# A change to a kernel

A Trainium2 kernel in Tile for eight cores. Each change is traced through the code before it is run; then its result is given, and at the end why.

## The inputs

From the reference program:

~~~python
kernel_name = 'mk_adj_preln_d2_adj_r2_cf1ab8'
~~~

The reference program's inputs, by name, type and shape, before any split over the cores:

~~~text
x: bfloat16 [4096, 128]
adj: bfloat16 [4096, 4096]
L0_gnn_W: bfloat16 [128, 128]
L0_gnn_a: bfloat16 [256, 1]
L1_gnn_v_node_feats: bfloat16 [4096, 128]
L1_gnn_uv_W1: bfloat16 [128, 128]
L1_gnn_uv_b1: bfloat16 [128]
L1_gnn_uv_W2: bfloat16 [128, 128]
L1_gnn_uv_b2: bfloat16 [128]
L1_gnn_uv_W3: bfloat16 [128, 128]
L1_gnn_uv_b3: bfloat16 [128]
L1_gnn_vu_W1: bfloat16 [128, 128]
L1_gnn_vu_b1: bfloat16 [128]
L1_gnn_vu_W2: bfloat16 [128, 128]
L1_gnn_vu_b2: bfloat16 [128]
L1_gnn_vu_W3: bfloat16 [128, 128]
L1_gnn_vu_b3: bfloat16 [128]
~~~

## The kernel

This version passes the check below. Lines that stand in the diff are not repeated here, as marked.

~~~python
from concourse import mybir
from concourse.masks import make_identity
BF = mybir.dt.bfloat16
F32 = mybir.dt.float32
I32 = mybir.dt.int32
ALU = mybir.AluOpType
ACT = mybir.ActivationFunctionType
AX = mybir.AxisListType
ET = mybir.EngineType
# ... lines 10 to 16 stand in the diff
def kernel(tc, ins, outs):
    nc = tc.nc
    adj, x, out = ins["adj"], ins["x"], outs[0]
    PE, DVE, SC, PL, SP = nc.tensor, nc.vector, nc.scalar, nc.gpsimd, nc.sync
    with tc.sbuf_pool(name="cst", bufs=1) as cst, tc.sbuf_pool(name="l0", bufs=1) as l0, \
            tc.sbuf_pool(name="rot", bufs=2) as rot:
        ms = tc.manual_schedule()
        ms.__enter__()
        xs = cst.tile([128, 4, 128], BF, name="xs")
        SP.dma_start(out=xs[:], in_=x[:, :].rearrange("(p b) f -> p b f", p=128))
        W = cst.tile([128, 128], BF, name="W")
        SC.dma_start(out=W[:], in_=ins["L0_gnn_W"][:, :])
# ... lines 29 to 52 stand in the diff
        DVE.memset(ones[:], 1.0)
        onesc = cst.tile([128, 1], F32, name="onesc")
        DVE.memset(onesc[:], 1.0)
        warm = cst.tile([1, 128], BF, name="warm")
        SC.activation(warm[:], ones[:], ACT.Exp)
        mhalf = cst.tile([128, 4], F32, name="mhalf")
        DVE.memset(mhalf[:], -0.5)
        ident = cst.tile([128, 128], BF, name="ident")
        make_identity(nc, ident[:])
        ident32 = cst.tile([128, 128], F32, name="ident32")
        PL.tensor_copy(ident32[:], ident[:])
        nident32 = cst.tile([128, 128], F32, name="nident32")
        PL.tensor_scalar(nident32[:], ident[:], -1.0, None, op0=ALU.mult)
        onesr = cst.tile([1, 128], F32, name="onesr")
        PL.memset(onesr[:], 1.0)
        topr = cst.tile([1, 128], F32, name="topr")
        PL.memset(topr[:], TOP)
        AT = [l0.tile([128, 4, 512], BF, name=f"AT{R}") for R in range(8)]
        Mp = [rot.tile([128, 8, 512], BF, name=f"M{R}", tag="M", bufs=4) for R in range(4)]
        M = [Mp[R // 2][:, (R % 2) * 4:(R % 2) * 4 + 4, :] for R in range(8)]
# ... lines 73 to 85 stand in the diff
            mv = rot.tile([128, n, 2], F32, name="mv", tag="mv")
            rs = rot.tile([128, n], F32, name="rs", tag="rs")
            for b in range(n):
                DVE.bn_stats(st[:, b, :], src[:, b, :])
                DVE.bn_aggr(mv[:, b, :], st[:, b, :])
            PL.tensor_scalar(rs[:], mv[:, :, 1], 1e-5, None, op0=ALU.add)
            PL.tensor_tensor(out=rs[:], in0=rs[:], in1=mhalf[:, 0:n], op=ALU.pow)
            return mv, rs
        with tc.psum_pool(name="pe", bufs=1) as pse, tc.psum_pool(name="pt", bufs=4) as pst, \
                tc.psum_pool(name="pm", bufs=2) as psm:
            ep = pse.tile([128, 4, 8], F32, name="ep")
            wu = psm.tile([128, 512], F32, name="wu", tag="wu", bufs=1)
            def warmup(n):
                for i in range(n):
                    PE.matmul(wu[:], zeros[:, 0:128], zeros[:], start=True, stop=True)
            warmup(5)
            PE.matmul(ep[:].rearrange("p b c -> p (b c)"), zeros[:, 0:128], zeros[:, 0:32], start=True, stop=False, skip_group_check=True)
            mv, rs = ln_stats(xs, 4)
            wT_ps = psm.tile([128, 128], BF, name="wTps", tag="m")
            PE.transpose(wT_ps[:], W[:], ident[:])
            wT = l0.tile([128, 128], BF, name="wT")
            SC.copy(wT[:], wT_ps[:])
            w12_ps = psm.tile([128, 2, 128], F32, name="w12ps", tag="m")
            warmup(1)
            for c in range(2):
                PE.matmul(w12_ps[:, c, :], a2[:, c:c + 1].to_broadcast([128, 128]), wT[:], start=True, stop=True)
            warmup(3)
# ... lines 113 to 139 stand in the diff
                    tp = pst.tile([128, 2, 512], BF, name="tp", tag="tp")
                    for tt in range(2):
                        t = t2 * 2 + tt
                        for b in range(4):
# ... lines 144 to 301 stand in the diff
                DVE.tensor_copy(f["c2b"][:], c2[:])
                f["b1s"] = cst.tile([128, 1], F32, name=p + "b1s")
# ... lines 304 to 330 stand in the diff
                    c = rot.tile([128, 4, 512], F32, name="c", tag="M", bufs=4)
                    q = rot.tile([128, 4, 512], F32, name="q", tag="M", bufs=4)
                    DVE.tensor_scalar(c[:], AT[R][:], 0.0, NEG, op0=ALU.is_equal, op1=ALU.mult)
                    for i, op in ((0, ALU.is_gt), (1, ALU.is_lt)):
                        DVE.scalar_tensor_tensor(q[:], AT[R][:], 0.0, e2A[:, R, :, i:i + 1].to_broadcast([128, 4, 512]), op0=op, op1=ALU.mult)
                        DVE.tensor_tensor(out=c[:], in0=c[:], in1=q[:], op=ALU.add)
                    return c, q
                mm = rot.tile([128, 2, 512], F32, name="mm", tag="mm", bufs=1)
                for R in range(8):
                    c, q = score(R)
                    DVE.tensor_reduce(out=q[:, 0, :], in_=c[:].rearrange("p t i -> p i t"), axis=AX.X, op=ALU.max)
                    if R == 0:
                        DVE.tensor_copy(mm[:, 0, :], q[:, 0, :])
                    else:
                        DVE.tensor_tensor(out=mm[:, 0, :], in0=mm[:, 0, :], in1=q[:, 0, :], op=ALU.max)
                mc = rot.tile([128, 4], F32, name="mc", tag="mc", bufs=1)
                ones32 = rot.tile([128, 128], F32, name="ones32", tag="ones32", bufs=1)
                DVE.memset(ones32[:], 1.0)
                for b in range(4):
                    bl = slice(b * 128, (b + 1) * 128)
                    mt = psq.tile([128, 128], F32, name="mt", tag="q")
                    PE.transpose(mt[:], mm[:, 0, bl], ident32[:])
                    DVE.tensor_reduce(out=mc[:, b:b + 1], in_=mt[:], axis=AX.X, op=ALU.max)
                    dg = rot.tile([128, 128], F32, name="dg", tag="dg", bufs=1)
                    DVE.tensor_scalar(dg[:], ident32[:], mc[:, b:b + 1], None, op0=ALU.mult)
# ... lines 356 to 407 stand in the diff
            ov = out[:, :].rearrange("(r p b) f -> p r b f", r=8, p=128)
            for r in range(5):
                p = "uv" if r % 2 == 0 else "vu"
                W1, W2, W3 = (wt[p, i][0] for i in (1, 2, 3))
                f = fw[p]
                X = [psx.tile([128, 128], F32, name=f"X{b}", tag=f"X{b}") for b in range(4)]
                un = [rot.tile([128, 128], BF, name=f"u_{b}", tag=f"un{b}") for b in range(4)]
                seen = [0] * 4
                arrived = set()
                xb, p1, p2 = {}, {}, {}
                for tok in ORDER:
                    if tok[0] != "m":
                        t, b = tok
                        if t not in arrived:
                            arrive(r, t)
                            arrived.add(t)
                        for R in range(8):
                            PE.matmul(X[b][:], uA[r][t][:, R, :], AT[R][:, t, b * 128:(b + 1) * 128],
                                      start=seen[b] == 0, stop=seen[b] == 31)
                            seen[b] += 1
                        if seen[b] == 32:
                            xb[b] = rot.tile([128, 128], BF, name="xb", tag=f"xb{b}")
                            DVE.tensor_copy(xb[b][:], X[b][:])
                        continue
                    _, g, b = tok
                    q = psq.tile([128, 128], F32, name=f"q{g}", tag="q")
                    if g == 1:
                        PE.matmul(q[:], W1[:], xb[b][:], start=True, stop=True)
                        p1[b] = rot.tile([128, 128], BF, name="p1", tag=f"p1{b}")
                        SC.activation(p1[b][:], q[:], ACT.Relu, bias=f["b1s"][:], scale=0.99)
                    elif g == 2:
                        PE.matmul(q[:], f["W12"][:], xb[b][:], start=True, stop=False)
                        PE.matmul(q[:], W2[:], p1[b][:], start=False, stop=True)
                        p2[b] = rot.tile([128, 128], BF, name="p2", tag=f"p2{b}")
                        SC.activation(p2[b][:], q[:], ACT.Relu, bias=f["c2s"][:], scale=0.99)
                    else:
                        PE.matmul(q[:], xb[b][:], f["W123"][:], start=True, stop=False)
                        PE.matmul(q[:], p1[b][:], f["W23"][:], start=False, stop=False)
                        PE.matmul(q[:], p2[b][:], W3[:], start=False, stop=True)
                        z3 = rot.tile([128, 128], F32, name="z3", tag=f"z3{b}")
                        DVE.tensor_tensor(out=z3[:], in0=q[:], in1=f["c3"][:], op=ALU.add)
                        if r < 4:
                            DVE.scalar_tensor_tensor(un[b][:], z3[:], 0.01, z3[:], op0=ALU.mult, op1=ALU.max)
                            send(r + 1, b, un[b])
                        else:
                            DVE.scalar_tensor_tensor(z3[:], z3[:], 0.01, z3[:], op0=ALU.mult, op1=ALU.max)
                            DVE.tensor_tensor(out=un[b][:], in0=z3[:], in1=x1[b][:], op=ALU.add)
                            incs[5, b] = cc.remote_dma_broadcast_einops(oA[b // 2][:, :, b % 2, :], un[b][:], remote_sem=cc.sems[24 + b], repeat="R p f -> S p R f")
            for b in range(4):
                cc.wait_inc(cc.sems[24 + b], incs[5, b], acquire=[oA[b // 2][:, :, b % 2, :]])
            cm.__exit__(None, None, None)
            for g in range(2):
                SP.dma_start(out=ov[:, :, g * 2:g * 2 + 2, :], in_=oA[g][:])
            ms.__exit__(None, None, None)
~~~

## The check

Each version is built for the chip and then run in the instruction-level simulator with its race detector on. The run must end, and the outputs must be finite and agree with the reference within bounds. A version can fail by a data race, a semaphore race, a deadlock, NaN or inf, wrong values, a read of memory that it has not written, or a refusal by the build. The simulator fills memory that was never written with NaN and refuses most reads of bytes that still belong to an earlier tile. Tile gives a tile its slot at its first write; tiles of one tag take their slots in the order in which the code first writes them, while other ready work may be reordered; a deadlock over slots is found when the kernel is built.

## Change 1, to the kernel above

~~~diff
--- before.py
+++ after.py
@@ -10,7 +10,8 @@
 C8 = ("core_a", "core_b", "hbm")
 G8 = [list(range(8))]
 NEG = -9.0e15
-TOP = 68.0
+TOP = 30.0
+HIGH = 68.0
 LOW = -76.0
 def input_shard_spec():
     return {"adj": (C8, None), "x": (C8, None)}
@@ -29,24 +30,24 @@
         a2 = cst.tile([128, 2], BF, name="a2")
         SP.dma_start(out=a2[:], in_=ins["L0_gnn_a"][:, :].rearrange("(c p) o -> p (c o)", p=128))
         av = adj[:, :].rearrange("(p b) j -> p b j", p=128)
-        chunks = []
-        for R in range(8):
-            ch = rot.tile([128, 4, 512], BF, name=f"ch{R}", tag="ch", bufs=4)
-            SP.dma_start(out=ch[:], in_=av[:, :, R * 512:(R + 1) * 512])
-            chunks.append(ch)
+        chunks = [rot.tile([128, 4, 512], BF, name=f"ch{R}", tag="ch", bufs=4) for R in range(4)]
+        def load_chunk(R):
+            SP.dma_start(out=chunks[R][:], in_=av[:, :, R * 512:(R + 1) * 512])
+        for R in range(4):
+            load_chunk(R)
         wt = {}
         for pre in ("uv", "vu"):
             for i in (1, 2, 3):
-                t = cst.tile([128, 128], BF, name=f"{pre}W{i}")
-                SP.dma_start(out=t[:], in_=ins[f"L1_gnn_{pre}_W{i}"][:, :])
-                bsrc = ins[f"L1_gnn_{pre}_b{i}"]
-                if i < 3:
-                    tb = cst.tile([128, 1], BF, name=f"{pre}b{i}")
-                    SP.dma_start(out=tb[:], in_=bsrc[:].rearrange("(p o) -> p o", o=1))
-                else:
-                    tb = cst.tile([1, 128], BF, name=f"{pre}b{i}")
-                    SP.dma_start(out=tb[:], in_=bsrc[:].rearrange("(o f) -> o f", o=1))
-                wt[pre, i] = (t, tb)
+                wt[pre, i] = (cst.tile([128, 128], BF, name=f"{pre}W{i}"),
+                              cst.tile([128, 1] if i < 3 else [1, 128], BF, name=f"{pre}b{i}"))
+        def load_weights():
+            for pre in ("uv", "vu"):
+                for i in (1, 2, 3):
+                    t, tb = wt[pre, i]
+                    PL.memset(t[0:1, 0:1], 0.0)
+                    SP.dma_start(out=t[:], in_=ins[f"L1_gnn_{pre}_W{i}"][:, :])
+                    bsrc = ins[f"L1_gnn_{pre}_b{i}"]
+                    SP.dma_start(out=tb[:], in_=bsrc[:].rearrange("(p o) -> p o", o=1) if i < 3 else bsrc[:].rearrange("(o f) -> o f", o=1))
         zeros = cst.tile([128, 512], BF, name="zeros")
         DVE.memset(zeros[:], 0.0)
         ones = cst.tile([1, 128], BF, name="ones")
@@ -73,13 +74,17 @@
         x1 = [cst.tile([128, 128], F32, name=f"x1_{b}") for b in range(4)]
         hwA = l0.tile([128, 8, 4, 128], BF, name="hwA")
         hws = [l0.tile([128, 4, 128], BF, name=f"hws{R}") for R in range(8)]
-        sA = l0.tile([128, 8, 4, 8], BF, name="sA")
+        sA = l0.tile([128, 8, 4, 2], BF, name="sA")
+        s2A = l0.tile([128, 8, 4, 2], BF, name="s2A")
+        fA = l0.tile([128, 8, 4], F32, name="fA")
+        onesb = cst.tile([128, 1], BF, name="onesb")
+        DVE.memset(onesb[:], 1.0)
         eA = l0.tile([128, 8, 4], F32, name="eA")
-        e2A = l0.tile([128, 8, 4, 4], F32, name="e2A")
+        e2A = l0.tile([128, 8, 4, 2], F32, name="e2A")
         uA = [[l0.tile([128, 8, 128], BF, name=f"uA{r}_{t}") for t in range(4)] for r in range(5)]
         oA = [l0.tile([128, 8, 2, 128], BF, name=f"oA{t}") for t in range(2)]
-        bufs = [sA, hwA, eA, e2A] + [t for row in uA for t in row] + oA
-        cm = tc.collective(replica_groups=G8, shared_outs=[t[:] for t in bufs], sems=28)
+        bufs = [sA, s2A, fA, hwA, eA, e2A] + [t for row in uA for t in row] + oA
+        cm = tc.collective(replica_groups=G8, shared_outs=[t[:] for t in bufs], sems=32)
         cc = cm.__enter__()
         def ln_stats(src, n):
             st = rot.tile([128, n, 6], F32, name="st", tag="st")
@@ -113,27 +118,26 @@
             w12 = l0.tile([128, 2, 128], F32, name="w12")
             SC.copy(w12[:], w12_ps[:])
             r32 = l0.tile([128, 4, 128], F32, name="r32")
-            s_r = l0.tile([128, 4, 2], F32, name="s_r")
             for b in range(4):
                 DVE.tensor_scalar(r32[:, b, :], xs[:, b, :], mv[:, b, 0:1], 0.0, op0=ALU.subtract, op1=ALU.max)
-            for b in range(4):
-                for c in range(2):
+            def scores(c, name):
+                s_r = l0.tile([128, 4], F32, name="sr" + name)
+                for b in range(4):
                     jk = rot.tile([128, 128], F32, name="jk", tag="jk")
                     DVE.tensor_tensor_reduce(out=jk[:], in0=r32[:, b, :], in1=w12[:, c, :], scale=1.0, scalar=0.0,
-                                             op0=ALU.mult, op1=ALU.add, accum_out=s_r[:, b, c:c + 1])
-            s32 = l0.tile([128, 4, 2], F32, name="s32")
-            DVE.tensor_tensor(out=s32[:], in0=s_r[:], in1=rs[:].unsqueeze(2).to_broadcast([128, 4, 2]), op=ALU.mult)
-            sx = l0.tile([128, 4, 8], BF, name="sx")
-            sv = sx[:, :, 0:4].rearrange("p b (c h) -> p b c h", h=2)
-            DVE.memset(sx[:, :, 4:8], 1.0)
-            DVE.tensor_tensor(out=sv[:, :, :, 0], in0=s_r[:], in1=rs[:].unsqueeze(2).to_broadcast([128, 4, 2]), op=ALU.mult)
-            DVE.tensor_tensor(out=sv[:, :, :, 1], in0=s32[:], in1=sv[:, :, :, 0], op=ALU.subtract)
+                                             op0=ALU.mult, op1=ALU.add, accum_out=s_r[:, b:b + 1])
+                sx = l0.tile([128, 4, 2], BF, name="sx" + name)
+                s32 = l0.tile([128, 4], F32, name="s32" + name)
+                DVE.tensor_tensor(out=s32[:], in0=s_r[:], in1=rs[:], op=ALU.mult)
+                DVE.tensor_tensor(out=sx[:, :, 0], in0=s_r[:], in1=rs[:], op=ALU.mult)
+                DVE.tensor_tensor(out=sx[:, :, 1], in0=s32[:], in1=sx[:, :, 0], op=ALU.subtract)
+                return sx
+            sx = scores(0, "1")
             inc = cc.remote_dma_broadcast_einops(sA[:], sx[:], remote_sem=cc.sems[0], repeat="R p b f -> S p R b f")
             cc.wait_inc(cc.sems[0], inc, acquire=[sA[:]])
             h = l0.tile([128, 4, 128], BF, name="h")
             for b in range(4):
                 PL.tensor_scalar(h[:, b, :], r32[:, b, :], rs[:, b:b + 1], None, op0=ALU.mult)
-            Ns = {}
             def trans(R):
                 tps = []
                 for t2 in range(2):
@@ -144,158 +148,112 @@
                             PE.transpose(tp[:, tt, b * 128:(b + 1) * 128], chunks[R][:, b, t:t + 509:4], ident[:])
                     tps.append(tp)
                 SC.copy(AT[R][:, 0:2, :], tps[0][:])
-                if R > 0:
+                if 0 < R < 7:
                     DVE.tensor_copy(AT[R][:, 2:4, :], tps[1][:])
                 else:
                     SC.copy(AT[R][:, 2:4, :], tps[1][:])
                 for t2 in range(2):
                     sl = slice(t2 * 2, t2 * 2 + 2)
-                    DVE.tensor_scalar(M[R][:, sl, :], AT[R][:, sl, :], 0.0, None, op0=ALU.is_gt)
+                    DVE.tensor_scalar(M[R][:, sl, :], tps[t2][:] if R == 7 else AT[R][:, sl, :], 0.0, None, op0=ALU.is_gt)
+                if R < 4:
+                    chunks.append(rot.tile([128, 4, 512], BF, name=f"ch{R + 4}", tag="ch", bufs=4))
+                    if R == 0:
+                        DVE.memset(chunks[4][0:1, 0, 0:2], 0.0)
+                    load_chunk(R + 4)
             def epass(R):
                 for t in range(4):
                     for b in range(4):
                         last = R == 7 and t == 3 and b == 3
-                        PE.matmul(ep[:, b, 0:4], M[R][:, t, b * 128:(b + 1) * 128], sA[:, R, t, 0:4], start=False, stop=last, skip_group_check=True)
+                        PE.matmul(ep[:, b, 0:2], M[R][:, t, b * 128:(b + 1) * 128], sA[:, R, t, :], start=False, stop=last, skip_group_check=True)
             trans(0)
             trans(1)
-            for R in range(2):
-                Ns[R] = rot.tile([128, 4, 512], BF, name="N", tag="N", bufs=4)
-                PL.tensor_scalar(Ns[R][:], AT[R][:], 0.0, None, op0=ALU.is_lt)
             trans(2)
             trans(3)
+            epass(0)
+            epass(1)
             hT_ps = psm.tile([128, 4, 128], BF, name="hTps", tag="m")
             for b in range(4):
                 PE.transpose(hT_ps[:, b, :], h[:, b, :], ident[:])
             hT = l0.tile([128, 4, 128], BF, name="hT")
             SC.copy(hT[:], hT_ps[:])
             trans(4)
-            epass(0)
-            epass(1)
-            trans(5)
+            epass(2)
             hw_ps = psm.tile([128, 4, 128], F32, name="hwps", tag="m")
             for b in range(4):
                 PE.matmul(hw_ps[:, b, :], hT[:, b, :], W[:], start=True, stop=True)
             hw = l0.tile([128, 4, 128], BF, name="hw")
             SC.copy(hw[:], hw_ps[:])
-            epass(2)
+            inc = cc.remote_dma_broadcast_einops(hwA[:], hw[:], remote_sem=cc.sems[1], repeat="R p b f -> S p R b f")
+            cc.wait_inc(cc.sems[1], inc, acquire=[hwA[:]])
             epass(3)
+            trans(5)
             epass(4)
             trans(6)
             epass(5)
-            inc = cc.remote_dma_broadcast_einops(hwA[:], hw[:], remote_sem=cc.sems[1], repeat="R p b f -> S p R b f")
-            cc.wait_inc(cc.sems[1], inc, acquire=[hwA[:]])
             trans(7)
             epass(6)
             epass(7)
-            e0 = l0.tile([128, 4, 2], F32, name="e0")
-            DVE.tensor_reduce(out=e0[:], in_=ep[:, :, 0:4].rearrange("p b (c h) -> p b c h", h=2), axis=AX.X, op=ALU.add)
+            e0 = l0.tile([128, 4], F32, name="e0")
+            DVE.tensor_reduce(out=e0[:], in_=ep[:, :, 0:2], axis=AX.X, op=ALU.add)
             e1 = l0.tile([128, 4], F32, name="e1")
-            DVE.scalar_tensor_tensor(e1[:], e0[:, :, 0], 0.2, e0[:, :, 0], op0=ALU.mult, op1=ALU.max)
+            DVE.scalar_tensor_tensor(e1[:], e0[:], 0.2, e0[:], op0=ALU.mult, op1=ALU.max)
             inc = cc.remote_dma_broadcast_einops(eA[:], e1[:], remote_sem=cc.sems[2], repeat="R p b -> S p R b")
             cc.wait_inc(cc.sems[2], inc, acquire=[eA[:]])
+            load_weights()
         with tc.psum_pool(name="px", bufs=1) as psx, tc.psum_pool(name="pq", bufs=3) as psq:
             fw = {p: {} for p in ("uv", "vu")}
-            def tr(name, src):
-                ps = psq.tile([128, 128], BF, name=name + "ps", tag="q")
-                PE.transpose(ps[:], src[:], ident[:])
-                t = cst.tile([128, 128], BF, name=name)
-                SC.copy(t[:], ps[:])
-                return t
-            def ev_ps(name, lhsT, rhs, shape, scale, dt=BF):
-                ps = psq.tile(shape, F32, name=name + "ps", tag="q")
-                PE.matmul(ps[:], lhsT, rhs, start=True, stop=True)
-                t = cst.tile(shape, dt, name=name)
-                SC.activation(t[:], ps[:], ACT.Copy, scale=scale)
-                return t
-            wu2 = psx.tile([128, 512], F32, name="wu2", tag="X3")
-            def warmup(n):
-                for i in range(n):
-                    PE.matmul(wu2[:], zeros[:, 0:128], zeros[:], start=True, stop=True)
-            epn = psq.tile([128, 4, 8], F32, name="epn", tag="epn", bufs=1)
-            PE.matmul(epn[:].rearrange("p b c -> p (b c)"), zeros[:, 0:128], zeros[:, 0:32], start=True, stop=False, skip_group_check=True)
-            def nmask(R):
-                Ns[R] = rot.tile([128, 4, 512], BF, name="N", tag="N" if R < 4 else "ch", bufs=4)
-                DVE.tensor_scalar(Ns[R][:], AT[R][:], 0.0, None, op0=ALU.is_lt)
-            def epn_mm(R):
-                for t in range(4):
-                    for b in range(4):
-                        last = R == 7 and t == 3 and b == 3
-                        yield lambda t=t, b=b, last=last: PE.matmul(
-                            epn[:, b, 0:5], Ns[R][:, t, b * 128:(b + 1) * 128], sA[:, R, t, 0:5], start=False, stop=last, skip_group_check=True)
-            def epn_pass(R):
-                for f in epn_mm(R):
-                    f()
-            for p in ("uv", "vu"):
-                for i in (1, 2):
-                    fw[p][f"W{i}T"] = tr(f"{p}W{i}T", wt[p, i][0])
-            mx_ps = psq.tile([128, 128], F32, name="mxps", tag="q")
+            mx_ps = psq.tile([128, 128], F32, name="mxps", tag="s", bufs=1)
             PE.matmul(mx_ps[:], onesr[:], topr[:], start=True, stop=False)
-            nmask(2)
-            epn_pass(0)
-            epn_pass(1)
             pmax = l0.tile([128, 1], F32, name="pmax")
-            DVE.tensor_reduce(out=pmax[:], in_=eA[:], axis=AX.XY, op=ALU.max)
+            DVE.tensor_reduce(out=pmax[:], in_=e1[:], axis=AX.X, op=ALU.max)
             PE.matmul(mx_ps[:], pmax[:].to_broadcast([128, 128]), nident32[:], start=False, stop=True)
-            nmask(3)
-            warmup(7)
-            epn_pass(2)
             nsh = l0.tile([128, 1], F32, name="nsh")
             DVE.tensor_reduce(out=nsh[:], in_=mx_ps[:], axis=AX.X, op=ALU.min)
+            G = [psx.tile([128, 132], F32, name=f"G{b}", tag=f"X{b}") for b in range(4)]
+            wu2 = psq.tile([128, 512], F32, name="wu2", tag="q")
+            for i in range(6):
+                PE.matmul(wu2[:], zeros[:, 0:128], zeros[:], start=True, stop=True)
+            for b in range(4):
+                PE.matmul(G[b][:], zeros[:, 0:128], zeros[:, 0:132], start=True, stop=False, skip_group_check=True)
             w32 = l0.tile([128, 8, 4], F32, name="w32")
             SC.activation(w32[:], eA[:], ACT.Exp, bias=nsh[:])
             w = l0.tile([128, 8, 4], BF, name="w")
-            DVE.tensor_copy(w[:], w32[:])
-            for R in range(8):
-                for t in range(4):
-                    if t == 3 or (t == 2 and R % 2):
-                        SC.activation(hws[R][:, t, :], hwA[:, R, t, :], ACT.Copy, scale=w32[:, R, t:t + 1])
-                    else:
-                        eng = PL if t == 1 and R % 2 else DVE
-                        eng.tensor_scalar(hws[R][:, t, :], hwA[:, R, t, :], w32[:, R, t:t + 1], None, op0=ALU.mult)
-            Z = psq.tile([128, 4], F32, name="Z", tag="q")
-            PE.matmul(Z[:], zeros[:, 0:128], zeros[:, 0:4], start=True, stop=False, skip_group_check=True)
-            G = [psx.tile([128, 128], F32, name=f"G{b}", tag=f"X{b}") for b in range(4)]
-            def gpass(b, fill=()):
-                fill, n = list(fill), 0
-                for R in range(8):
-                    for t in range(4):
-                        k = R * 4 + t
-                        PE.matmul(G[b][:], AT[R][:, t, b * 128:(b + 1) * 128], hws[R][:, t, :], start=k == 0, stop=k == 31)
-                        PE.matmul(Z[:, b:b + 1], M[R][:, t, b * 128:(b + 1) * 128], w[:, R, t:t + 1], start=False,
-                                  stop=(k == 31 and b == 3), skip_group_check=True)
-                        while n * 32 < len(fill) * (k + 1):
-                            fill[n]()
-                            n += 1
-            for R in (4, 5, 6, 7):
-                nmask(R)
-            gpass(0)
-            gpass(1, [f for R in (3, 4, 5, 6, 7) for f in epn_mm(R)])
-            en0 = l0.tile([128, 4, 2], F32, name="en0")
-            DVE.tensor_reduce(out=en0[:], in_=epn[:, :, 0:4].rearrange("p b (c h) -> p b c h", h=2), axis=AX.X, op=ALU.add)
-            e2 = l0.tile([128, 4, 4], F32, name="e2")
-            DVE.memset(e2[:, :, 3:4], 0.0)
-            DVE.tensor_copy(e2[:, :, 2:3], epn[:, :, 4:5])
-            en1 = l0.tile([128, 4, 2], F32, name="en1")
-            for c in range(2):
-                DVE.tensor_tensor(out=en1[:, :, c], in0=e0[:, :, c], in1=en0[:, :, 1 - c], op=ALU.add)
-            DVE.scalar_tensor_tensor(e2[:, :, 0:2], en1[:], 0.2, en1[:], op0=ALU.mult, op1=ALU.max)
-            pmin = l0.tile([128, 1], F32, name="pmin")
-            DVE.tensor_reduce(out=pmin[:], in_=eA[:], axis=AX.XY, op=ALU.min)
-            mn_ps = psq.tile([128, 128], F32, name="mnps", tag="q")
-            PE.matmul(mn_ps[:], pmin[:].to_broadcast([128, 128]), ident32[:], start=True, stop=True)
-            emin = l0.tile([128, 1], F32, name="emin")
-            DVE.tensor_reduce(out=emin[:], in_=mn_ps[:], axis=AX.X, op=ALU.min)
-            zf = l0.tile([128, 2], F32, name="zf")
-            DVE.tensor_tensor(out=emin[:], in0=emin[:], in1=nsh[:], op=ALU.add)
-            DVE.tensor_scalar(zf[:, 0:1], emin[:], LOW, None, op0=ALU.is_lt)
-            for p in ("uv", "vu"):
-                W1, W2, W3 = (wt[p, i][0] for i in (1, 2, 3))
+            for k in range(32):
+                R, t = k // 4, k % 4
+                if k == 2:
+                    DVE.tensor_copy(w[:], w32[:])
+                if k % 4 == 1:
+                    SC.activation(hws[R][:, t, :], hwA[:, R, t, :], ACT.Copy, scale=w32[:, R, t:t + 1])
+                else:
+                    eng = PL if k % 8 == 7 else DVE
+                    eng.tensor_scalar(hws[R][:, t, :], hwA[:, R, t, :], w32[:, R, t:t + 1], None, op0=ALU.mult)
+            zf = l0.tile([128, 4], F32, name="zf")
+            ng = l0.tile([128, 8], F32, name="ng")
+            ni = l0.tile([128, 8], F32, name="ni")
+            pm = l0.tile([128, 2], F32, name="pm")
+            def neg_act(R):
+                jn = rot.tile([128, 4, 512], BF, name="jn", tag="jn", bufs=1)
+                SC.activation(jn[:], AT[R][:], ACT.Relu, scale=-1e30, accum_out=ng[:, R:R + 1])
+            def neg_dve(R):
+                DVE.tensor_reduce(out=ni[:, R:R + 1], in_=AT[R][:], axis=AX.XY, op=ALU.min)
+            def ev(name, shape, dt, ps, scale=None):
+                t = cst.tile(shape, dt, name=name)
+                if scale is None:
+                    DVE.tensor_copy(t[:], ps[:])
+                else:
+                    DVE.tensor_scalar(t[:], ps[:], scale, None, op0=ALU.mult)
+                return t
+            def p_tr(p, i):
+                ps = psq.tile([128, 128], BF, name="trps", tag="q")
+                PE.transpose(ps[:], wt[p, i][0][:], ident[:])
+                fw[p][f"W{i}T"] = ev(f"{p}W{i}T", [128, 128], BF, ps)
+            def p_mm(p, key, lhsT, rhs, shape, dt=BF):
+                ps = psq.tile(shape, F32, name="mmps", tag="q")
+                PE.matmul(ps[:], lhsT, rhs, start=True, stop=True)
+                fw[p][key] = ev(p + key, shape, dt, ps, 0.01)
+            def p_c2(p):
                 f = fw[p]
-                f["W12"] = ev_ps(p + "W12", f["W1T"][:], W2[:], [128, 128], 0.01)
-                f["W23"] = ev_ps(p + "W23", f["W2T"][:], W3[:], [128, 128], 0.01)
-                f["c2a"] = ev_ps(p + "c2a", W2[:], wt[p, 1][1][:], [128, 1], 0.01, F32)
-            for p in ("uv", "vu"):
-                f = fw[p]
+                p_mm(p, "c2a", wt[p, 2][0][:], wt[p, 1][1][:], [128, 1], F32)
                 c2 = cst.tile([128, 1], F32, name=p + "c2")
                 DVE.tensor_tensor(out=c2[:], in0=f["c2a"][:], in1=wt[p, 2][1][:], op=ALU.add)
                 f["c2b"] = cst.tile([128, 1], BF, name=p + "c2b")
@@ -304,27 +262,131 @@
                 DVE.tensor_scalar(f["b1s"][:], wt[p, 1][1][:], 0.99, None, op0=ALU.mult)
                 f["c2s"] = cst.tile([128, 1], F32, name=p + "c2s")
                 DVE.tensor_scalar(f["c2s"][:], c2[:], 0.99, None, op0=ALU.mult)
-            DVE.tensor_reduce(out=zf[:, 1:2], in_=e2[:, :, 2], axis=AX.X, op=ALU.max)
-            gpass(2)
-            fl_ps = psq.tile([1, 2], F32, name="flps", tag="q")
-            PE.matmul(fl_ps[:], onesc[:], zf[:], start=True, stop=True)
-            fl32 = l0.tile([1, 1], F32, name="fl32")
-            DVE.tensor_reduce(out=fl32[:], in_=fl_ps[:], axis=AX.X, op=ALU.max)
-            flag = l0.tile([1, 1], I32, name="flag")
-            DVE.tensor_scalar(flag[:], fl32[:], 0.0, None, op0=ALU.is_gt)
-            for p in ("uv", "vu"):
-                W3 = wt[p, 3][0]
+            def p_c3(p):
                 f = fw[p]
-                f["W123"] = ev_ps(p + "W123", f["W1T"][:], f["W23"][:], [128, 128], 0.01)
-                c3a = ev_ps(p + "c3a", f["c2b"][:].to_broadcast([128, 128]), W3[:], [128, 128], 0.01, F32)
+                p_mm(p, "c3a", f["c2b"][:].to_broadcast([128, 128]), wt[p, 3][0][:], [128, 128], F32)
                 b3_ps = psq.tile([128, 128], F32, name="b3ps", tag="q")
                 PE.matmul(b3_ps[:], ones[:], wt[p, 3][1][:], start=True, stop=True)
                 f["c3"] = cst.tile([128, 128], F32, name=p + "c3")
-                DVE.tensor_tensor(out=f["c3"][:], in0=b3_ps[:], in1=c3a[:], op=ALU.add)
-            gpass(3)
-            rZ = l0.tile([128, 4], F32, name="rZ")
+                DVE.tensor_tensor(out=f["c3"][:], in0=b3_ps[:], in1=f["c3a"][:], op=ALU.add)
+            prep = [lambda p=p, i=i: p_tr(p, i) for p in ("uv", "vu") for i in (1, 2)]
+            for p in ("uv", "vu"):
+                prep.append(lambda p=p: p_mm(p, "W12", fw[p]["W1T"][:], wt[p, 2][0][:], [128, 128]))
+                prep.append(lambda p=p: p_mm(p, "W23", fw[p]["W2T"][:], wt[p, 3][0][:], [128, 128]))
+                prep.append(lambda p=p: p_c2(p))
+            for p in ("uv", "vu"):
+                prep.append(lambda p=p: p_mm(p, "W123", fw[p]["W1T"][:], fw[p]["W23"][:], [128, 128]))
+                prep.append(lambda p=p: p_c3(p))
+            incs = {}
+            def send(r, b, src):
+                incs[r, b] = cc.remote_dma_broadcast_einops(uA[r][b][:], src[:], remote_sem=cc.sems[4 + 4 * r + b], repeat="R p f -> S p R f")
+            def arrive(r, b):
+                cc.wait_inc(cc.sems[4 + 4 * r + b], incs[r, b], acquire=[uA[r][b][:]])
+            def tail(b, tag):
+                rz = rot.tile([128, 1], F32, name="rz", tag="rz")
+                mv = rot.tile([128, 2], F32, name="mvt", tag="mvt")
+                st = rot.tile([128, 6], F32, name="stt", tag="stt")
+                rst = rot.tile([128, 1], F32, name="rst", tag="rst")
+                rl = rot.tile([128, 128], F32, name="rl", tag="rl")
+                u = rot.tile([128, 128], BF, name="u0", tag=f"{tag}{b}")
+                DVE.tensor_scalar(rz[:], G[b][:, 128:129], 1e-37, None, op0=ALU.max)
+                DVE.reciprocal(rz[:], rz[:])
+                DVE.scalar_tensor_tensor(x1[b][:], G[b][:, 0:128], rz[:], xs[:, b, :], op0=ALU.mult, op1=ALU.add)
+                DVE.bn_stats(st[:], x1[b][:])
+                DVE.bn_aggr(mv[:], st[:])
+                DVE.tensor_scalar(rst[:], mv[:, 1:2], 1e-5, None, op0=ALU.add)
+                PL.tensor_tensor(out=rst[:], in0=rst[:], in1=mhalf[:, 0:1], op=ALU.pow)
+                DVE.tensor_scalar(rl[:], x1[b][:], mv[:, 0:1], 0.0, op0=ALU.subtract, op1=ALU.max)
+                DVE.tensor_scalar(u[:], rl[:], rst[:], None, op0=ALU.mult)
+                return u
+            gi, zq, step = 0, [], 0
+            def gmm(k, b):
+                R, t = k // 4, k % 4
+                bl = slice(b * 128, (b + 1) * 128)
+                PE.matmul(G[b][:, 0:128], AT[R][:, t, bl], hws[R][:, t, :], start=False, stop=k == 31, skip_group_check=True)
+                zq.append((k, b))
+            def zmm(n):
+                while zq and n > 0:
+                    n -= 1
+                    k, b = zq.pop(0)
+                    R, t = k // 4, k % 4
+                    PE.matmul(G[b][:, 128:129], M[R][:, t, b * 128:(b + 1) * 128], w[:, R, t:t + 1], start=False, stop=k == 31, skip_group_check=True)
+            neg_act(0)
+            for k in range(16):
+                for b in range(4):
+                    gmm(k, b)
+                    if k >= 6:
+                        zmm(1)
+                if k >= 4 and prep:
+                    prep.pop(0)()
+                if k in (5, 8, 11, 14):
+                    neg_act(1 + (k - 5) // 3)
+            while prep:
+                prep.pop(0)()
+            for R in (5, 6, 7):
+                neg_dve(R)
+            DVE.tensor_reduce(out=pm[:, 0:1], in_=eA[:], axis=AX.XY, op=ALU.max)
+            DVE.tensor_reduce(out=pm[:, 1:2], in_=eA[:], axis=AX.XY, op=ALU.min)
+            DVE.tensor_scalar(zf[:, 0:1], pm[:, 0:1], nsh[:], HIGH, op0=ALU.add, op1=ALU.is_gt)
+            DVE.tensor_scalar(zf[:, 1:2], pm[:, 1:2], nsh[:], LOW, op0=ALU.add, op1=ALU.is_lt)
+            nb = l0.tile([128, 1], F32, name="nb")
+            DVE.tensor_reduce(out=nb[:], in_=ni[:, 5:8], axis=AX.X, op=ALU.min)
+            DVE.tensor_scalar(zf[:, 2:3], nb[:], 0.0, None, op0=ALU.is_lt)
+            zq.sort(key=lambda v: v[1])
+            for b in range(4):
+                old = [v for v in zq if v[1] == b]
+                for k in range(16, 32):
+                    gmm(k, b)
+                    mine = [v for v in zq if v[1] == b]
+                    rest = [v for v in zq if v[1] != b]
+                    zq[:] = mine
+                    zmm(2)
+                    zq[:] = zq + rest
+                mine = [v for v in zq if v[1] == b]
+                rest = [v for v in zq if v[1] != b]
+                zq[:] = mine
+                zmm(99)
+                zq[:] = rest
+                if b == 2:
+                    DVE.tensor_reduce(out=zf[:, 3:4], in_=ng[:, 0:5], axis=AX.X, op=ALU.max)
+                    inc = cc.remote_dma_broadcast_einops(fA[:], zf[:], remote_sem=cc.sems[28], repeat="R p c -> S p R c")
+                    cc.wait_inc(cc.sems[28], inc, acquire=[fA[:]])
+                send(0, b, tail(b, "un"))
+            fm = l0.tile([128, 1], F32, name="fm")
+            DVE.tensor_reduce(out=fm[:], in_=fA[:], axis=AX.XY, op=ALU.max)
+            fl_ps = psq.tile([1, 1], F32, name="flps", tag="s", bufs=1)
+            PE.matmul(fl_ps[:], onesc[:], fm[:], start=True, stop=True)
+            flag = l0.tile([1, 1], I32, name="flag")
+            DVE.tensor_scalar(flag[:], fl_ps[:], 0.0, None, op0=ALU.is_gt)
             rv = nc.values_load(flag[:], engines=(ET.PE, ET.DVE, ET.Activation, ET.Pool), min_val=0, max_val=1)
             with tc.If(rv > 0, preferred_fallthrough_block=False):
+                seen0 = rot.tile([128, 4], BF, name="seen0", tag="seen0", bufs=1)
+                for b in range(4):
+                    arrive(0, b)
+                    DVE.tensor_copy(seen0[:, b:b + 1], uA[0][b][:, 0, 0:1])
+                sx2 = scores(1, "2")
+                inc = cc.remote_dma_broadcast_einops(s2A[:], sx2[:], remote_sem=cc.sems[29], repeat="R p b f -> S p R b f")
+                cc.wait_inc(cc.sems[29], inc, acquire=[s2A[:]])
+                en = psq.tile([128, 4, 8], F32, name="en", tag="q")
+                PE.matmul(en[:].rearrange("p b c -> p (b c)"), zeros[:, 0:128], zeros[:, 0:32], start=True, stop=False, skip_group_check=True)
+                for R in range(8):
+                    N = rot.tile([128, 4, 512], BF, name="N", tag="N", bufs=2)
+                    Mr = rot.tile([128, 4, 512], BF, name="Mr", tag="jn2", bufs=2)
+                    DVE.tensor_scalar(N[:], AT[R][:], 0.0, None, op0=ALU.is_lt)
+                    DVE.tensor_scalar(Mr[:], AT[R][:], 0.0, None, op0=ALU.is_gt)
+                    for t in range(4):
+                        for b in range(4):
+                            bl = slice(b * 128, (b + 1) * 128)
+                            for o, m, sv in ((0, N, sA), (2, N, s2A), (4, Mr, s2A)):
+                                PE.matmul(en[:, b, o:o + 2], m[:, t, bl], sv[:, R, t, :], start=False,
+                                          stop=(R == 7 and t == 3 and b == 3 and o == 4), skip_group_check=True)
+                en0 = rot.tile([128, 4, 3], F32, name="en0", tag="en0", bufs=1)
+                DVE.tensor_reduce(out=en0[:], in_=en[:, :, 0:6].rearrange("p b (c h) -> p b c h", h=2), axis=AX.X, op=ALU.add)
+                en1 = rot.tile([128, 4, 2], F32, name="en1", tag="en1", bufs=1)
+                DVE.tensor_tensor(out=en1[:, :, 0], in0=e0[:], in1=en0[:, :, 1], op=ALU.add)
+                DVE.tensor_tensor(out=en1[:, :, 1], in0=en0[:, :, 0], in1=en0[:, :, 2], op=ALU.add)
+                e2 = rot.tile([128, 4, 2], F32, name="e2", tag="e2", bufs=1)
+                DVE.scalar_tensor_tensor(e2[:], en1[:], 0.2, en1[:], op0=ALU.mult, op1=ALU.max)
                 inc = cc.remote_dma_broadcast_einops(e2A[:], e2[:], remote_sem=cc.sems[3], repeat="R p b c -> S p R b c")
                 cc.wait_inc(cc.sems[3], inc, acquire=[e2A[:]])
                 def score(R):
@@ -356,52 +418,28 @@
                     mb_ps = psq.tile([128, 128], F32, name="mbps", tag="q")
                     PE.matmul(mb_ps[:], ones32[:], dg[:], start=True, stop=True)
                     DVE.tensor_copy(mm[:, 1, bl], mb_ps[:])
-                PE.matmul(Z[:], zeros[:, 0:128], zeros[:, 0:4], start=True, stop=False, skip_group_check=True)
+                for b in range(4):
+                    PE.matmul(G[b][:], zeros[:, 0:128], zeros[:, 0:132], start=True, stop=False, skip_group_check=True)
                 for R in range(8):
                     c, q = score(R)
                     DVE.tensor_tensor(out=c[:], in0=c[:], in1=mm[:, 1:2, :].to_broadcast([128, 4, 512]), op=ALU.subtract)
-                    E = rot.tile([128, 4, 512], BF, name="E", tag="N", bufs=4)
-                    P = rot.tile([128, 4, 512], BF, name="P", tag="N", bufs=4)
+                    E = rot.tile([128, 4, 512], BF, name="E", tag="N", bufs=2)
+                    P = rot.tile([128, 4, 512], BF, name="P", tag="jn2", bufs=2)
                     SC.activation(E[:], c[:], ACT.Exp)
                     DVE.tensor_tensor(out=P[:], in0=E[:], in1=AT[R][:], op=ALU.mult)
                     for t in range(4):
                         for b in range(4):
                             bl = slice(b * 128, (b + 1) * 128)
                             k = R * 4 + t
-                            PE.matmul(G[b][:], P[:, t, bl], hwA[:, R, t, :], start=k == 0, stop=k == 31)
-                            PE.matmul(Z[:, b:b + 1], E[:, t, bl], sx[:, 0, 4:5], start=False, stop=(k == 31 and b == 3), skip_group_check=True)
-            DVE.tensor_scalar(rZ[:], Z[:], 1e-37, None, op0=ALU.max)
-            DVE.reciprocal(rZ[:], rZ[:])
-            u0 = [rot.tile([128, 128], BF, name=f"u0_{b}", tag=f"un{b}") for b in range(4)]
-            rls, rss, incs = {}, {}, {}
-            def send(r, b, src):
-                incs[r, b] = cc.remote_dma_broadcast_einops(uA[r][b][:], src[:], remote_sem=cc.sems[4 + 4 * r + b], repeat="R p f -> S p R f")
-            def arrive(r, b):
-                cc.wait_inc(cc.sems[4 + 4 * r + b], incs[r, b], acquire=[uA[r][b][:]])
-            def tail_a(bs):
-                n = len(bs)
-                mv = rot.tile([128, n, 2], F32, name="mv", tag="mvt")
-                st = rot.tile([128, n, 6], F32, name="st", tag="stt")
-                rs = rot.tile([128, n], F32, name="rs", tag="rst")
-                for b in bs:
-                    DVE.scalar_tensor_tensor(x1[b][:], G[b][:], rZ[:, b:b + 1], xs[:, b, :], op0=ALU.mult, op1=ALU.add)
-                for i, b in enumerate(bs):
-                    DVE.bn_stats(st[:, i, :], x1[b][:])
-                for i, b in enumerate(bs):
-                    DVE.bn_aggr(mv[:, i, :], st[:, i, :])
-                PL.tensor_scalar(rs[:], mv[:, :, 1], 1e-5, None, op0=ALU.add)
-                PL.tensor_tensor(out=rs[:], in0=rs[:], in1=mhalf[:, 0:n], op=ALU.pow)
-                for i, b in enumerate(bs):
-                    rls[b] = rot.tile([128, 128], F32, name="rl", tag=f"rl{b}", bufs=1)
-                    DVE.tensor_scalar(rls[b][:], x1[b][:], mv[:, i, 0:1], 0.0, op0=ALU.subtract, op1=ALU.max)
-                    rss[b] = rs[:, i:i + 1]
-            def tail_s(b):
-                DVE.tensor_scalar(u0[b][:], rls[b][:], rss[b], None, op0=ALU.mult)
-                send(0, b, u0[b])
-            tail_a((0, 1))
-            tail_a((2, 3))
-            for b in range(4):
-                tail_s(b)
+                            PE.matmul(G[b][:, 0:128], P[:, t, bl], hwA[:, R, t, :], start=False, stop=k == 31, skip_group_check=True)
+                            PE.matmul(G[b][:, 128:129], E[:, t, bl], onesb[:], start=False, stop=k == 31, skip_group_check=True)
+                redo = 0
+                for b in range(4):
+                    redo += cc.remote_dma_broadcast_einops(uA[0][b][:], tail(b, "us")[:], remote_sem=cc.sems[30], repeat="R p f -> S p R f")
+                cc.wait_inc(cc.sems[30], redo, acquire=[uA[0][b][:] for b in range(4)])
+                rd = psq.tile([128, 128], F32, name="rd", tag="q")
+                for b in range(4):
+                    PE.matmul(rd[:, 0:8], uA[0][b][:, 0, :], uA[0][b][:, :, 0], start=True, stop=True)
             ORDER = [(0, 0), (0, 1), (0, 2), (0, 3), (1, 0), (2, 0), (1, 2), (2, 3), (3, 0), (2, 1), (1, 3), ("m", 1, 0), (1, 1), (2, 2),
                      ("m", 2, 0), (3, 2), ("m", 3, 0), (3, 1), (3, 3), ("m", 1, 2), ("m", 1, 1), ("m", 1, 3), ("m", 2, 2), ("m", 2, 1),
                      ("m", 2, 3), ("m", 3, 2), ("m", 3, 1), ("m", 3, 3)]
~~~

### Trace

1. Hunks in order.
   - TOP is 30, HIGH is new.
   - `ch`: four tiles up front, the rest inside `trans`. Weights load in `load_weights()`.
   - Shared buffers: sA has 2 columns; s2A and fA are new; e2A has 2 columns; sems go from 28 to 32.
   - `scores(c, name)` replaces the s_r block. The `Ns` masks leave the fast path.
   - `trans(7)` builds M from PSUM. The ep pass uses 2 columns. The shift comes from local e1.
   - G is [128,132], with the denominator in column 128. `prep`, `neg_act`, `neg_dve` and `tail` are new.
   - The flag goes through fA on sem 28. The If body uses sems 29, 3 and 30 and tags N, jn2, us, seen0.

2. Chunks. At R=0, `chunks.append(...)` makes ch4. Its first write is `DVE.memset(chunks[4][0:1, 0, 0:2], 0.0)`, which takes ch0's slot after the eight PE transposes of each half have read ch0. `load_chunk(4)` then follows the memset. At R=3, ch7 takes ch3's slot by DMA. Slots go 0-3, then 0-3 again. Can SP block something PE needs? SP's loads here wait on transposes already ahead in PE's order and, for ch4, on the DVE memset, so no cycle forms.

3. Weights. `PL.memset(t[0:1, 0:1], 0.0)` writes first and the DMA overwrites the whole tile. Biases are written only by DMA. The first reader is `p_tr`, after `load_weights()` under the same names. Each W and b is written before its read.

4. PSUM reads in `trans(7)`. `SC.copy` and DVE `is_gt` both read the same 2 KiB tp bank. Could the two reads collide? The Trainium skill states that ScalarE and VectorE reads of one bank × quadrant raise an error. Both touch one tile, and Tile serializes any same-bank pair of two engines within a tensor. That closes it.

5. Banks. First pools: ep 1, tp 4, wu 1, m 2, which is 8. Second pools: X0-X3 4, q 3, s 1, which is 8. G is 528 bytes and wu2 is 2048, one bank each. mx_ps and fl_ps share `s`; mx_ps is last read by the nsh reduce, before fl_ps is written.

6. Accumulation in G. `PE.matmul(G[b][:], zeros..., start=True, stop=False)` covers columns 0-131 on 128 partitions; every later matmul has `start=False`. The PSUM page of the Trainium skill says a first matmul clears the bank's bits and writes set them per column, so both column ranges add onto zero. No second `start` appears in that bank before the If body, which restarts all four deliberately.

7. The zq queue. For k=0..15, 64 gmm append 64 entries; k=6..15 pop 40, leaving 24, six per b. Sorting by b is stable. For b=0, 16 more are appended, `zmm(2)` has room for 32 against 22, and `zmm(99)` drains any remainder. k=31 is last for each b. Every (k,b) is used once, before `tail(b)`. `w` is written at hws step k==2, ahead of all zmm.

8. The shift. mx_ps[m,n] = 30 − pmax[n], and the min gives nsh = 30 − local max. Do differing shifts between cores harm the result? G and its column 128 use the same core's w, so the factor cancels in `rz`. A larger remote e gives up to exp(68) before HIGH flags it, about 3e29, finite in fp32 and bf16. Below LOW the flag is raised too.

9. The flag. ng columns 0-4 are written by `neg_act(0)` and k = 5, 8, 11, 14; ni columns 5-7 by `neg_dve`. For nonnegative adj, Relu(−1e30·x) is 0. zf columns 0, 1, 2 and 3 are all written before the fA send at b==2. All terms are nonnegative, fA is the same on every core after the wait on sem 28, and so every core takes the same branch. Waiting at b==2 needs only peers' earlier sends, hence no cycle.

10. prep. There are 14 closures; k=4..15 pops 12 and the `while` takes 2. W1T and W2T come first, then W12, W23 and c2b, then W123 and c3a. Each read follows its writer. Single PSUM inputs go to DVE, and Pool touches SBUF only.

11. Semaphores. 0-3, 4-23, 24-27, 28, 29 and 30 fit 32. In the If body, can a redo write race the first send to uA[0]? Each core does `arrive(0, b)`, DVE reads it into seen0, then `scores(1, "2")` on DVE precedes the s2A send; the peer's redo follows its wait on sem 29. That orders both. Sem 30 waits for the sum of four broadcasts, so no partial count meets it. Sems 4-7 are waited for a second time in ORDER with the same `incs[0, b]`. Read as a threshold, the second wait is met at once; the helper's body is not printed.

12. Slow-path maths. en columns give N·s1, N·s2, M·s2; en1[0] = e0 + N·s2 and en1[1] = N·s1 + M·s2, matching the removed cross sum. E and P reuse N and jn2 slots after their matmuls; c and q take M slots after all zmm.

13. Space, in bytes at 32-byte padding.
    - cst: 14400.
    - l0: AT 32768, hwA and hws 16384, small shared tiles 768, uA 40960, oA 4096, wT/w12/r32 3328, scores 192, h/hT/hw 3072, the rest 544; total 102112.
    - rot: ch 16384, M 32768, mm 4096, mc/ones32/dg 1056, stats 320, jk 1024, jn+N+jn2 20480, tail 1280, un and us 4096, xb/p1/p2 6144, z3 4096, other 160; total 91904.
    - The sum is 208416, against about 208 KiB. It fits with about 4576 to spare.

14. Slots of `un{b}`: u0, then r=0's un, fill two; r=1 waits for u0's broadcast, as two buffers permit. X[b] waits for `tail`'s read of G, in the fast path or the If body. No cycle.

15. Weighing. No fault was followed to an end. The riskiest new access is the redo overwrite of uA[0], closed by the seen0 read before `inc = cc.remote_dma_broadcast_einops(s2A[:], sx2[:], ...)`. Remaining doubts are the repeated wait on sems 4-7 and the 4.5 KB margin. The forecast is that the version passes.

Verdict before the run: it passes the check (chance of passing: 73 in 100).

### Result

The version passed the check.

## Why change 1 passed

A near version deadlocked:

~~~text
concourse.bass_interp.DeadlockException: Deadlock detected!
Tile c_1585 (needed by I-1587, InstTensorScalarPtr from kernel.py::394) is waiting for a slot of tag 'M' of pool 'rot' (bufs=4); all of that tag's slots are held by M0_162, M1_163, M2_164, M3_165.
If the tiles on a line above must be live at the same time, raise bufs= for their tag or give some of them another tag.
Core 0, ins I-1588, InstTensorScalarPtr from kernel.py::396 deadlocked waiting for instruction I-1587, InstTensorScalarPtr from kernel.py::394 to start in instruction I-1588
[cut]
~~~

From that version to this one (the hunks that bear on the fault; 3 others are left out):

~~~diff
--- before.py
+++ after.py
@@ -373,9 +372,11 @@
                 for R in range(8):
                     N = rot.tile([128, 4, 512], BF, name="N", tag="N", bufs=2)
+                    Mr = rot.tile([128, 4, 512], BF, name="Mr", tag="jn2", bufs=2)
                     DVE.tensor_scalar(N[:], AT[R][:], 0.0, None, op0=ALU.is_lt)
+                    DVE.tensor_scalar(Mr[:], AT[R][:], 0.0, None, op0=ALU.is_gt)
                     for t in range(4):
                         for b in range(4):
                             bl = slice(b * 128, (b + 1) * 128)
-                            for o, m, sv in ((0, N, sA), (2, N, s2A), (4, M[R], s2A)):
+                            for o, m, sv in ((0, N, sA), (2, N, s2A), (4, Mr, s2A)):
                                 PE.matmul(en[:, b, o:o + 2], m[:, t, bl], sv[:, R, t, :], start=False,
                                           stop=(R == 7 and t == 3 and b == 3 and o == 4), skip_group_check=True)
~~~

The place most likely to break is the slot handover inside the If. `score` asks for `c` and `q` under tag 'M' (`bufs=4`), and the four slots already hold `Mp`, the positive masks, allocated outside. In the passing version every read of `M` comes earlier, in `epass` and `zmm`. The redo body builds its own mask instead: `Mr = rot.tile(..., tag="jn2", bufs=2)`, written from `AT[R]`. So all four mask tiles have had their last read before the If.

The near version fed `M[R]` to the `en` matmuls inside the If. Its message has `c_1585` waiting for tag 'M' while `M0_162` to `M3_165` hold every slot. Its `score` takes the same four slots.

The message states who holds the slots. That a tile from outside, last read inside the If, is released only after the If is the likely reason, since the If is scheduled as one unit. The rule comes from the message and the code.

The kernel before the change also put `c` and `q` on tag 'M' inside its If. There the last `M` reads stood in `gpass`, before the If.

On a chip. No chip run of this version is shown, and a pass in the simulator leaves that open.

The trace in hindsight. Step 12's "c and q take M slots after all zmm" is the deciding line, but it does not name the If or why `Mr` exists. Step 13 is false: "oA 4096" should be 8192, as two tiles of 8 × 2 × 128 bf16 take 4096 bytes each. So l0 is 106208, the sum 212512, and about 300 bytes remain, not 4576. In step 11, "follows its wait on sem 29" misdescribes the mechanism: `cc.wait_inc` executes nothing. The redo is held because the `en` matmuls read acquired `s2A` and feed `e2`, then `tail`. Step 9's "Waiting at b==2" is false for the same reason: nothing waits at that line, and the wait falls on the first reader of acquired `fA`, the `fm` reduce after the loop. The doubt over space is settled by the pass as far as the check goes; over the repeated wait on sems 4-7, "met at once" was a guess about a helper that executes no wait.

To carry over. When a tile allocated inside an If shares a tag with tiles allocated outside it, check that those older tiles have no read or write left inside the If or after it, unless the tag has slots to spare, and add up every tile's bytes when the margin is small.
